# A change to a kernel

A Trainium2 kernel in raw Bass for eight cores. Each change is traced through the code before it is run; then its result is given, and at the end why.

## The inputs

From the reference program:

~~~python
kernel_name = 'mk_recurrent_d1_jaxref_r8_1c3831'
~~~

The reference program's inputs, by name, type and shape, before any split over the cores:

~~~text
L0_attn_x: float32 [32, 256, 128]
L0_attn_rel_pos: float32 [16, 256]
L0_attn_in_proj_w: float32 [384, 128]
L0_attn_in_proj_b: float32 [384]
L0_attn_out_w: float32 [128, 128]
L0_attn_out_b: float32 [128]
L0_attn_w1: float32 [512, 128]
L0_attn_b1: float32 [512]
L0_attn_w2: float32 [128, 512]
L0_attn_b2: float32 [128]
L0_attn_ln1_g: float32 [128]
L0_attn_ln1_b: float32 [128]
L0_attn_ln2_g: float32 [128]
L0_attn_ln2_b: float32 [128]
L0_ffn_W_r: float32 [128, 128]
L0_ffn_W_k: float32 [128, 128]
L0_ffn_W_v: float32 [128, 128]
L0_ffn_mu_r: float32 [128]
L0_ffn_mu_k: float32 [128]
~~~

## The kernel

This version passes the check below. Parts that the changes do not touch are left out, as marked.

~~~python
from contextlib import ExitStack
import numpy as np
import concourse.bass as bass
from concourse import mybir
CORES = 8
ALL_BATCHES, SEQ, EMB, HEADS = 32, 256, 128, 16
BATCHES = ALL_BATCHES // CORES
PAIRS = BATCHES // 2
LAST, LATE = BATCHES - 1, BATCHES - 2
HEAD_DIM = EMB // HEADS
TILE = 128
TT = SEQ // TILE
HIDDEN = 4 * EMB
FT = HIDDEN // TILE
EPS = 1e-5
BOTH_SCALE, BOTH_OFFSET = 1 + EPS, EPS * EPS
MASKED = -1e30
QSCALE = HEAD_DIM ** -0.5
PARTS = 3
STACK = PARTS * (PARTS + 1) // 2 * HEAD_DIM
HALF = HEADS // 2
GROUP = 4
GROUPS = HEADS // GROUP
ALL_GROUPS = BATCHES * GROUPS
SCORES = TILE + SEQ
UNITS = 3
SQUARE = 32
TURN_LAG = 1
VALUE_LAG = 2
CHAIN = 9
THIRD_BY_SCALAR = (0, 3, 5, 8, 9, 10, 13, 14)
WARM_PRODUCTS = 10
C_ID = 0
C_WQ = C_ID + EMB
C_WK_ATT = C_WQ + EMB
C_BQ = C_WK_ATT + EMB
C_BK = C_BQ + 1
C_G1 = C_BK + 1
C_L1 = C_G1 + 1
C_G2 = C_L1 + 1
C_L2 = C_G2 + 1
C_MR = C_L2 + 1
C_MK = C_MR + 1
C_BV = C_MK + 1
C_B1 = C_BV + 1
C_MIX = C_B1 + FT
C_WV_ATT = C_MIX
C_WR = C_WV_ATT + EMB
C_WK = C_WR + EMB
C_WV = C_WK + EMB
C_MLP = C_WV + EMB
C_WO = C_MLP
C_W1 = C_WO + EMB
C_W2 = C_W1 + HIDDEN
C_BO = C_W2 + HIDDEN
C_B2 = C_BO + EMB
C_ALL = C_B2 + EMB
F32 = mybir.dt.float32
BF16 = mybir.dt.bfloat16
ALU = mybir.AluOpType
ACT = mybir.ActivationFunctionType
LOWS = [2] + [1] * (BATCHES - 1)
XH_BANK = ["psP0", "psB2", "psP1", "psP0"]
XN0_BANK = ["psP1", "psO", "psB2", "psO"]
Q_BANK = ["psB0", "psP0", "psB0", "psP1"]
K_BANK = ["psB1", "psA1", "psB1", "psP0"]
V_BANK = ["psB2", "psO"]
MIX_K_BANK = ["psP1", "psP1"]
MIX_R_BANK = ["psP0", "psP1"]
MIX_Y_BANK = ["psP0", "psP1"]
LATE_BANK = {(LAST, "attend"): "psB0", (LAST, "middle"): "psB1", (LATE, "middle"): "psB2"}
BIAS_BANK = "psP1"
LAST_UP_BANK = ["psA0", "psA1", "psB0", "psB2"]
LAST_DOWN_BANK = ["psO", "psB1"]
def group_heads(grp):
    return [grp // 2 * HALF + 2 * j + grp % 2 for j in range(GROUP)]
def head_of(n):
    return n // HEADS, group_heads(n % HEADS // GROUP)[n % GROUP]
def first_step(b):
    return (b + 1) * GROUPS - 1 + VALUE_LAG
def gated_block(nc, x, consts, rel_qk, out):
    parts_dram = nc.dram_tensor("parts_dram", (BATCHES, 2, PARTS, HEAD_DIM, HEADS, SEQ), BF16).ap()
    with ExitStack() as ctx:
        def sb(name, shape, dt=F32):
            return ctx.enter_context(nc.sbuf_tensor(name, shape, dt))
        def sem(name):
            return ctx.enter_context(nc.semaphore(name))
        cst = sb("cst", [128, C_ALL])
        ident = cst[:, C_ID:C_ID + EMB]
        wqs = sb("wqs", [128, EMB])
        bqs = sb("bqs", [128, 1])
        neghalf = sb("neghalf", [128, 2, BATCHES, TT])
        warm = sb("warm", [128, 1])
        idle = sb("idle", [128, 512], BF16)
        relA = sb("relA", [128, HEADS, SEQ])
        xin = sb("xin", [128, BATCHES, TT, EMB])
        stats = sb("stats", [128, BATCHES, TT, 6])
        mv = sb("mv", [128, BATCHES, TT, 2])
        lna = sb("lna", [128, 2, BATCHES, TT])
        rstd = sb("rstd", [128, 2, BATCHES, TT])
        negmean = sb("negmean", [128, BATCHES, TT])
        xn0 = sb("xn0", [128, BATCHES, TT, EMB])
        xh = sb("xh", [128, 2, TT, EMB])
        xn0T = sb("xn0T", [128, BATCHES, SEQ + 1])
        xn1T = sb("xn1T", [128, BATCHES, SEQ])
        rest = sb("rest", [128, 2, 2, SEQ])
        parts = sb("parts", [128, 2, PARTS, 2, SEQ], BF16)
        vst = sb("vst", [128, BATCHES, TT, HEADS, 32])
        dx = sb("dx", [128, 2, SEQ])
        xrT = sb("xrT", [128, 2, SEQ])
        xkT = sb("xkT", [128, 2, SEQ])
        krelu = sb("krelu", [128, 2 * SEQ])
        thr = sb("thr", [128, PAIRS, 2 * SEQ])
        thy = sb("thy", [128, 2 * SEQ])
        gate = sb("gate", [128, BATCHES, SEQ])
        qst = sb("qst", [STACK, BATCHES, HEADS, SEQ], BF16)
        kst = sb("kst", [STACK, BATCHES, HEADS, SEQ], BF16)
        score = sb("score", [128, 2, GROUP, SCORES])
        negmax = sb("negmax", [128, ALL_GROUPS * GROUP, TT])
        prob = sb("prob", [128, 2, UNITS, 512])
        heads = sb("heads", [128, 2, SEQ // SQUARE, 2, 2, HEAD_DIM])
        rsum = sb("rsum", [128, 2, SEQ // SQUARE, 2])
        on = sb("on", [128, SEQ // SQUARE, 2, 2, HEAD_DIM])
        bo = sb("bo", [128, EMB])
        onT = sb("onT", [128, SEQ])
        xb = sb("xb", [128, TT, EMB])
        x1 = sb("x1", [128, 2, TT, EMB])
        x1b = sb("x1b", [128, TT, EMB])
        gated = sb("gated", [128, TT, EMB])
        base = sb("base", [128, 2, TT, EMB])
        stats2 = sb("stats2", [128, TT, 6])
        mv2 = sb("mv2", [128, TT, 2])
        lnb = sb("lnb", [128, 3, TT])
        xh2 = sb("xh2", [128, TT, EMB])
        xmT = sb("xmT", [128, SEQ])
        hT = sb("hT", [128, FT, SEQ])
        gy = sb("gy", [128, TT, EMB])
        yo = sb("yo", [128, 2, TT, EMB])
        bank = {name: ctx.enter_context(nc.psum_tensor(name, [128, 512], F32))
                for name in ("psA0", "psA1", "psB0", "psB1", "psB2", "psO", "psP0", "psP1")}
        s_x = [sem(f"s_xin{b}") for b in range(BATCHES)]
        s_cqk, s_cmix, s_cmlp = sem("s_cqk"), sem("s_cmix"), sem("s_cmlp")
        s_relA = [sem(f"s_relA{h}") for h in range(2)]
        s_wq, s_fill, s_vfill, s_idle = sem("s_wq"), sem("s_fill"), sem("s_vfill"), sem("s_idle")
        s_stats, s_mv, s_lna, s_rstd = sem("s_stats"), sem("s_mv"), sem("s_lna"), sem("s_rstd")
        s_negmean, s_xh = sem("s_negmean"), sem("s_xh")
        s_xn0 = [sem(f"s_xnorm{b}") for b in range(BATCHES)]
        s_xTps, s_xn1T, s_xn0T = sem("s_xTps"), sem("s_xn1T"), sem("s_xn0T")
        s_qps, s_kaps, s_hi_q, s_hi = sem("s_qps"), sem("s_kaps"), sem("s_hi_q"), sem("s_hi")
        s_rest, s_mid = sem("s_rest"), sem("s_mid")
        s_low = [sem(f"s_low{b}") for b in range(BATCHES)]
        s_pout = [sem(f"s_pout{c}") for c in range(PARTS)]
        s_once = [sem(f"s_once{b}") for b in range(BATCHES)]
        s_stack = [sem(f"s_stack{b}") for b in range(BATCHES)]
        s_vps, s_v = sem("s_vps"), sem("s_v")
        s_dx, s_xk, s_xr = sem("s_dx"), sem("s_xk"), sem("s_xr")
        s_kps, s_krelu, s_kact = sem("s_kps"), sem("s_krelu"), sem("s_kact")
        s_rps, s_thr, s_yps, s_y2 = sem("s_rps"), sem("s_thr"), sem("s_yps"), sem("s_y2")
        s_thy, s_gate = sem("s_thy"), sem("s_gate")
        s_sps, s_max, s_turned, s_prob = sem("s_sps"), sem("s_max"), sem("s_turned"), sem("s_prob")
        s_less01, s_less2, s_less3 = sem("s_less01"), sem("s_less2"), sem("s_less3")
        s_pv, s_heads, s_rsum, s_on = sem("s_pv"), sem("s_heads"), sem("s_rsum"), sem("s_on")
        s_onT, s_attps, s_bvps, s_bo = sem("s_onT"), sem("s_attps"), sem("s_bvps"), sem("s_bo")
        s_xb, s_x1, s_st2, s_mv2 = sem("s_xb"), sem("s_x1"), sem("s_st2"), sem("s_mv2")
        s_var2, s_ln2, s_mean2 = sem("s_var2"), sem("s_ln2"), sem("s_mean2")
        s_xh2, s_x1b = sem("s_xh2"), sem("s_x1b")
        s_x2Tps, s_xmT, s_upps = sem("s_x2Tps"), sem("s_xmT"), sem("s_upps")
        s_h, s_hv = sem("s_h"), sem("s_hv")
        s_dnps, s_gy, s_gated, s_base = sem("s_dnps"), sem("s_gy"), sem("s_gated"), sem("s_base")
        s_halves = sem("s_halves")
        s_yo = [sem(f"s_yo{b}") for b in range(BATCHES)]
        s_out = [sem(f"s_out{b}") for b in range(BATCHES)]
        def col(c):
            return cst[:, c:c + 1]
        def spread(c):
            return cst[:, c:c + EMB].unsqueeze(1).to_broadcast([128, TT, EMB])
        def chains(s):
            return [(b, s - first_step(b)) for b in range(BATCHES) if 0 <= s - first_step(b) <= CHAIN]
        def chain_bank(b, job):
            late_bank = LATE_BANK.get((b, job))
            swap = b % 2 ^ (job == "up1")
            return late_bank or f"psP{swap}"
        block = ctx.enter_context(nc.Block())
        @block.sync
        def _(sp):
            xv = x.rearrange("b (t p) e -> b p t e", p=TILE)
            ov = out.rearrange("b (t p) e -> b p t e", p=TILE)
            def load_rel(h):
                heads = slice(h * HALF, (h + 1) * HALF)
                sp.dma_start(relA[:, heads], rel_qk[:, heads]).then_inc(s_relA[h], 16)
            def store_parts(b):
                last_rows = slice(STACK - HEAD_DIM, STACK)
                for c, (made, value) in enumerate(((s_hi, b + 1), (s_mid, 2 * b + 2), (s_low[b], LOWS[b]))):
                    sp.wait_ge(made, value)
                    stored = slice(0, 1) if c == PARTS - 1 else slice(0, 2)
                    sp.dma_start(parts_dram[b, stored, c].rearrange("i d h q -> (d h) i q"),
                                 parts[:, b % 2, c, stored]).then_inc(s_pout[c], 16)
                    if c == 0:
                        sp.dma_start(qst[last_rows, b], parts[:, b % 2, c, 0]).then_inc(s_once[b], 16)
                    if c == PARTS - 1:
                        sp.dma_start(kst[last_rows, b], parts[:, b % 2, c, 1]).then_inc(s_once[b], 16)
            def load_stack(b):
                def rows(c):
                    first = c * PARTS * HEAD_DIM
                    return slice(first, first + (PARTS - c) * HEAD_DIM)
                for c in range(PARTS - 1):
                    sp.wait_ge(s_pout[c], 16 * (b + 1))
                    part = parts_dram[b, 1, c:c + 1].rearrange("c d h q -> c d (h q)")
                    sp.dma_start(kst[rows(c), b], part.to_broadcast(
                        [PARTS - c, HEAD_DIM, HEADS * SEQ])).then_inc(s_stack[b], 16)
                for c in reversed(range(PARTS - 1)):
                    sp.wait_ge(s_pout[PARTS - 1 - c], 16 * (b + 1))
                    sp.dma_start(qst[rows(c), b], parts_dram[b, 0, 0:PARTS - c].rearrange(
                        "c d h q -> (c d) (h q)")).then_inc(s_stack[b], 16)
            def store_out(b):
                sp.wait_ge(s_yo[b], 1)
                sp.dma_start(ov[b], yo[:, b % 2]).then_inc(s_out[b], 16)
            def store_half(b, t):
                sp.wait_ge(s_halves, t + 1)
                sp.dma_start(ov[b, :, t], yo[:, b % 2, t]).then_inc(s_out[b], 16)
            sp.dma_start(xin[:, 0], xv[0]).then_inc(s_x[0], 16)
            sp.dma_start(cst[:, 0:C_MIX], consts[:, 0:C_MIX]).then_inc(s_cqk, 16)
            for b in range(1, BATCHES):
                sp.dma_start(xin[:, b], xv[b]).then_inc(s_x[b], 16)
            sp.dma_start(cst[:, C_MIX:C_MLP], consts[:, C_MIX:C_MLP]).then_inc(s_cmix, 16)
            load_rel(0)
            store_parts(0)
            load_stack(0)
            store_parts(1)
            load_rel(1)
            load_stack(1)
            sp.dma_start(cst[:, C_MLP:C_ALL], consts[:, C_MLP:C_ALL]).then_inc(s_cmlp, 16)
            for b in range(2, BATCHES):
                store_parts(b)
                load_stack(b)
            for b in range(LAST):
                store_out(b)
            for t in range(TT):
                store_half(LAST, t)
            for b in range(BATCHES):
                sp.wait_ge(s_out[b], 16 * TT if b == LAST else 16)
        @block.gpsimd
        def _(pool):
            def power(b0, b1, n):
                pool.wait_ge(s_lna, n)
                nc.gpsimd.tensor_tensor(rstd[:, :, b0:b1], lna[:, :, b0:b1], neghalf[:, :, b0:b1],
                                        ALU.pow).then_inc(s_rstd, 1)
            def norm0(b):
                pool.wait_ge(s_rstd, min(b + 2, 4))
                pool.wait_ge(s_negmean, min(b + 1, 3))
                for t in range(TT):
                    ins = nc.gpsimd.tensor_scalar(xn0[:, b, t], xin[:, b, t], negmean[:, b, t:t + 1],
                                                  rstd[:, 0, b, t:t + 1], ALU.add, ALU.mult)
                ins.then_inc(s_xn0[b], 1)
            def low(b):
                pool.wait_ge(s_mid, 2 * b + 2)
                if b >= 2:
                    pool.wait_ge(s_pout[2], 16 * (b - 1))
                    pool.wait_ge(s_once[b - 2], 16 * 2)
                nc.gpsimd.tensor_tensor(parts[:, b % 2, 2], rest[:, b % 2], parts[:, b % 2, 1],
                                        ALU.subtract).then_inc(s_low[b], 1)
            def differences(p):
                pool.wait_ge(s_xn0T, 2 * p + 2)
                if p:
                    pool.wait_ge(s_xk, p)
                    pool.wait_ge(s_xr, p)
                both = slice(2 * p, 2 * p + 2)
                nc.gpsimd.tensor_tensor(dx[:], xn0T[:, both, 1:SEQ + 1], xn0T[:, both, 0:SEQ],
                                        ALU.subtract).then_inc(s_dx, 1)
            def square(p):
                pool.wait_ge(s_krelu, p + 1)
                nc.gpsimd.tensor_tensor(krelu[:], krelu[:], krelu[:], ALU.mult).then_inc(s_kact, 1)
            def less_max(g):
                pool.wait_ge(s_max, GROUP * g + 2)
                for t, keys in enumerate((slice(0, TILE), slice(TILE, SCORES))):
                    rows = score[:, g % 2, 0:2, keys]
                    top = negmax[:, GROUP * g:GROUP * g + 2, t].unsqueeze(2).to_broadcast(list(rows.shape))
                    ins = nc.gpsimd.tensor_tensor(rows, top, rows, ALU.subtract)
                ins.then_inc(s_less01, 1)
            def residual(b):
                pool.wait_ge(s_bo, 1)
                pool.wait_ge(s_xn0[b], 1)
                if b:
                    pool.wait_ge(s_x1, TT * b)
                bias = bo[:].unsqueeze(1).to_broadcast([128, TT, EMB])
                nc.gpsimd.tensor_tensor(xb[:], xn0[:, b], bias, ALU.add).then_inc(s_xb, 1)
            def power2(b):
                pool.wait_ge(s_var2, b + 1)
                nc.gpsimd.tensor_tensor(lnb[:, 1], lnb[:, 0], neghalf[:, 0, 0], ALU.pow).then_inc(s_ln2, 1)
            def norm2(b):
                nc.gpsimd.tensor_scalar(lnb[:, 2], mv2[:, :, 0], -1.0, 1.0, ALU.mult, ALU.mult).then_inc(s_mean2, 1)
                pool.wait_ge(s_ln2, b + 1)
                pool.wait_ge(s_mean2, b + 1)
                if b:
                    pool.wait_ge(s_x2Tps, b)
                for t in range(TT):
                    ins = nc.gpsimd.tensor_scalar(xh2[:, t], x1[:, b % 2, t], lnb[:, 2, t:t + 1],
                                                  lnb[:, 1, t:t + 1], ALU.add, ALU.mult)
                ins.then_inc(s_xh2, 1)
            def without_down(b):
                pool.wait_ge(s_cmlp, 16)
                nc.gpsimd.tensor_tensor(x1b[:], x1[:, b % 2], spread(C_B2), ALU.add).then_inc(s_x1b, 1)
                pool.wait_ge(s_x1b, b + 1)
                pool.wait_ge(s_gate, b // 2 + 1)
                nc.gpsimd.tensor_tensor(gated[:], x1b[:], gate[:, b].rearrange("p (t e) -> p t e", t=TT),
                                        ALU.mult).then_inc(s_gated, 1)
                pool.wait_ge(s_gated, b + 1)
                nc.gpsimd.tensor_tensor(base[:, b % 2], gated[:], xin[:, b], ALU.add).then_inc(s_base, 1)
            def finish(b):
                pool.wait_ge(s_gy, b + 1)
                pool.wait_ge(s_base, b + 1)
                if b >= 2:
                    pool.wait_ge(s_out[b - 2], 16)
                nc.gpsimd.tensor_tensor(yo[:, b % 2], gy[:], base[:, b % 2], ALU.add).then_inc(s_yo[b], 1)
            nc.gpsimd.memset(neghalf[:], -0.5).then_inc(s_fill, 1)
            nc.gpsimd.memset(xn0T[:, :, 0:1], 0.0).then_inc(s_fill, 1)
            nc.gpsimd.memset(vst[:, 1:BATCHES], 0.0).then_inc(s_fill, 1)
            pool.wait_ge(s_fill, 3)
            pool.wait_ge(s_vfill, 1)
            for i in (1, 0):
                pool.wait_ge(s_lna, 1)
                nc.gpsimd.tensor_tensor(rstd[:, i, 0], lna[:, i, 0], neghalf[:, i, 0], ALU.pow).then_inc(s_rstd, 1)
            for gg in range(2):
                column = vst[:].rearrange("p s t (m g) w -> p (s t m) g w", g=2)[:, :, gg, 16 + 8 * gg:17 + 8 * gg]
                nc.gpsimd.memset(column, 1.0).then_inc(s_fill, 1)
            power(1, 2, 2)
            norm0(1)
            power(2, BATCHES, 3)
            norm0(2)
            norm0(3)
            differences(0)
            low(1)
            low(2)
            for s in range(ALL_GROUPS):
                if s == 2:
                    square(0)
                if s == 7:
                    square(1)
                less_max(s)
                if s == 2:
                    differences(1)
                if s == 3:
                    low(3)
                for b, at in chains(s):
                    if at == 1:
                        residual(b)
                    if at == 3 and b < LATE:
                        power2(b)
                        norm2(b)
                    if at == 6:
                        without_down(b)
                    if at == 8:
                        finish(b)
            power2(LATE)
            residual(LAST)
            finish(LATE - 1)
            power2(LAST)
            without_down(LATE)
            without_down(LAST)
            finish(LATE)
        @block.scalar
        def _(act):
            def turned(b):
                act.wait_ge(s_xTps, 2 * b + 1)
                nc.scalar.activation(xn1T[:, b], bank[XH_BANK[b]][:, 0:SEQ], ACT.Identity, scale=col(C_G1),
                                     bias=col(C_L1)).then_inc(s_xn1T, 1)
            def turned0(b):
                act.wait_ge(s_xTps, 2 * b + 2)
                nc.scalar.activation(xn0T[:, b, 1:SEQ + 1], bank[XN0_BANK[b]][:, 0:SEQ],
                                     ACT.Copy).then_inc(s_xn0T, 1)
            def high(b):
                act.wait_ge(s_qps, b + 1)
                if b >= 2:
                    act.wait_ge(s_pout[0], 16 * (b - 1))
                    act.wait_ge(s_once[b - 2], 16 * 2)
                nc.scalar.activation(parts[:, b % 2, 0, 0], bank[Q_BANK[b]][:, 0:SEQ], ACT.Identity,
                                     bias=bqs[:]).then_inc(s_hi_q, 1)
                act.wait_ge(s_kaps, b + 1)
                nc.scalar.activation(parts[:, b % 2, 0, 1], bank[K_BANK[b]][:, 0:SEQ], ACT.Identity,
                                     bias=col(C_BK)).then_inc(s_hi, 1)
            def middle(b):
                if b >= 2:
                    act.wait_ge(s_pout[1], 16 * (b - 1))
                for i in range(2):
                    act.wait_ge(s_rest, 2 * b + i + 1)
                    nc.scalar.activation(parts[:, b % 2, 1, i], rest[:, b % 2, i], ACT.Copy).then_inc(s_mid, 1)
            def values(p):
                act.wait_ge(s_vps, p + 1)
                dst = vst[:, 2 * p:2 * p + 2].rearrange("p s t h w -> p (s t h w)")
                dst = bass.AP(dst.tensor, dst.offset,
                              [list(dst.ap[0]), [64, 2 * TT * HEADS // 2], [32 + HEAD_DIM, 2], [1, HEAD_DIM]])
                nc.scalar.activation(dst, bank[V_BANK[p]][:].rearrange("p (m g w) -> p m g w", g=2, w=HEAD_DIM),
                                     ACT.Copy).then_inc(s_v, 1)
            def relu_k(p):
                act.wait_ge(s_kps, p + 1)
                if p:
                    act.wait_ge(s_yps, p)
                nc.scalar.activation(krelu[:], bank[MIX_K_BANK[p]][:], ACT.Relu, scale=0.5).then_inc(s_krelu, 1)
            def tanh_r(p):
                act.wait_ge(s_rps, p + 1)
                nc.scalar.activation(thr[:, p], bank[MIX_R_BANK[p]][:], ACT.Tanh, scale=0.5).then_inc(s_thr, 1)
            def tanh_y(p):
                act.wait_ge(s_y2, p + 1)
                if p:
                    act.wait_ge(s_gate, p)
                nc.scalar.activation(thy[:], thr[:, p], ACT.Tanh).then_inc(s_thy, 1)
            def less_max(g, j, done):
                n = GROUP * g + j
                act.wait_ge(s_max, n + 1)
                for t, keys in enumerate((slice(0, TILE), slice(TILE, SCORES))):
                    rows = score[:, g % 2, j, keys]
                    ins = nc.scalar.activation(rows, rows, ACT.Identity, scale=-1.0, bias=negmax[:, n, t:t + 1])
                ins.then_inc(done, 1)
            def exponentiate(g, i):
                act.wait_ge(s_turned, GROUP * g + (2 if i == 0 else GROUP))
                if g >= 2:
                    act.wait_ge(s_pv, g - 1)
                nc.scalar.activation(prob[:, g % 2, i], bank[f"psB{i}"][:], ACT.Exp).then_inc(s_prob, 1)
            def take_middle(b):
                act.wait_ge(s_x2Tps, b + 1)
                if b:
                    act.wait_ge(s_upps, 2 * b)
                nc.scalar.activation(xmT[:], bank[chain_bank(b, "middle")][:, 0:SEQ], ACT.Identity, scale=col(C_G2),
                                     bias=col(C_L2)).then_inc(s_xmT, 1)
            def hidden(b, i):
                act.wait_ge(s_upps, 2 * b + i + 1)
                if b:
                    act.wait_ge(s_dnps, b)
                ps = bank[chain_bank(b, f"up{i}")]
                for j in range(2):
                    k = 2 * i + j
                    ins = nc.scalar.activation(hT[:, k], ps[:, j * SEQ:(j + 1) * SEQ], ACT.Relu, bias=col(C_B1 + k))
                ins.then_inc(s_h, 1)
            act.wait_ge(s_fill, 1)
            nc.scalar.activation(warm[:], neghalf[:, 0, 0, 0:1], ACT.Exp)
            act.wait_ge(s_cqk, 16)
            turned(0)
            act.wait_ge(s_wq, 1)
            high(0)
            turned(1)
            middle(0)
            turned0(0)
            turned0(1)
            high(1)
            turned(2)
            middle(1)
            turned(3)
            high(2)
            turned0(2)
            turned0(3)
            middle(2)
            for s in range(ALL_GROUPS):
                g = s - TURN_LAG
                if s == 0:
                    relu_k(0)
                for b, at in chains(s):
                    if at == 6:
                        hidden(b, 1)
                if g >= 0:
                    exponentiate(g, 0)
                    exponentiate(g, 1)
                if s == 0:
                    tanh_r(0)
                if s == 7:
                    tanh_r(1)
                for b, at in chains(s):
                    if at == 4:
                        take_middle(b)
                if g >= 0:
                    exponentiate(g, 2)
                if s == 0:
                    act.wait_ge(s_fill, 5)
                    values(0)
                    values(1)
                    high(3)
                if s == 1:
                    middle(3)
                if s == 6:
                    tanh_y(0)
                if s == 10:
# ... lines 481 to 503 left out
        def _(dve):
            def token_stats(b):
                dve.wait_ge(s_x[b], 16)
                for t in range(TT):
                    ins = nc.vector.bn_stats(stats[:, b, t], xin[:, b, t])
                ins.then_inc(s_stats, 1)
            def token_means(b):
                dve.wait_ge(s_stats, b + 1)
                for t in range(TT):
                    ins = nc.vector.bn_aggr(mv[:, b, t], stats[:, b, t])
                ins.then_inc(s_mv, 1)
            def norm_args(b0, b1):
                dve.wait_ge(s_mv, b1)
                v = mv[:, b0:b1, :, 1]
                nc.vector.tensor_scalar(lna[:, 1, b0:b1], v, BOTH_SCALE, BOTH_OFFSET, ALU.mult, ALU.add)
                nc.vector.tensor_scalar(lna[:, 0, b0:b1], v, EPS, None, ALU.add).then_inc(s_lna, 1)
                nc.vector.tensor_scalar(negmean[:, b0:b1], mv[:, b0:b1, :, 0], -1.0, None,
                                        ALU.mult).then_inc(s_negmean, 1)
            def norm1(b):
                if b >= 2:
                    dve.wait_ge(s_xTps, 2 * (b - 2) + 1)
                for t in range(TT):
                    ins = nc.vector.tensor_scalar(xh[:, b % 2, t], xin[:, b, t], mv[:, b, t, 0:1],
                                                  rstd[:, 1, b, t:t + 1], ALU.subtract, ALU.mult)
                ins.then_inc(s_xh, 1)
            def remainder(b):
                if b >= 2:
                    dve.wait_ge(s_low[b - 2], LOWS[b - 2])
                dve.wait_ge(s_wq, 1)
                dve.wait_ge(s_hi_q, b + 1)
                nc.vector.scalar_tensor_tensor(out=rest[:, b % 2, 0], in0=bank[Q_BANK[b]][:, 0:SEQ], scalar=bqs[:],
                                               in1=parts[:, b % 2, 0, 0], op0=ALU.add,
                                               op1=ALU.subtract).then_inc(s_rest, 1)
                dve.wait_ge(s_hi, b + 1)
                nc.vector.scalar_tensor_tensor(out=rest[:, b % 2, 1], in0=bank[K_BANK[b]][:, 0:SEQ], scalar=col(C_BK),
                                               in1=parts[:, b % 2, 0, 1], op0=ALU.add,
                                               op1=ALU.subtract).then_inc(s_rest, 1)
            def mix(p, dst, c, done, used):
                both = slice(2 * p, 2 * p + 2)
                dve.wait_ge(s_dx, p + 1)
                if p:
                    dve.wait_ge(used, p)
                nc.vector.scalar_tensor_tensor(out=dst[:], in0=dx[:], scalar=col(c), in1=xn0T[:, both, 0:SEQ],
                                               op0=ALU.mult, op1=ALU.add).then_inc(done, 1)
            def product(p):
                dve.wait_ge(s_yps, p + 1)
                dve.wait_ge(s_thr, p + 1)
                nc.vector.scalar_tensor_tensor(out=thr[:, p], in0=thr[:, p], scalar=1.0, in1=bank[MIX_Y_BANK[p]][:],
                                               op0=ALU.add, op1=ALU.mult).then_inc(s_y2, 1)
            def gates(p):
                dve.wait_ge(s_thy, p + 1)
                nc.vector.scalar_tensor_tensor(out=gate[:, 2 * p:2 * p + 2].rearrange("p b n -> p (b n)"), in0=thy[:],
                                               scalar=1.0, in1=thr[:, p], op0=ALU.add, op1=ALU.mult).then_inc(s_gate, 1)
            def row_max(n):
                b, h = head_of(n)
                ps = bank[f"psA{n % 2}"]
                if b == 0 and n % (HEADS // 2) == 0:
                    dve.wait_ge(s_relA[h // HALF], 16)
                if n >= 2 * GROUP:
                    dve.wait_ge(s_turned, n - 2 * GROUP + 1)
                dve.wait_ge(s_sps, n + 1)
                for t, keys in enumerate((slice(0, TILE), slice(TILE, SCORES))):
                    ins = nc.vector.tensor_tensor_reduce(
                        out=score[:, n // GROUP % 2, n % GROUP, keys], in0=ps[:, keys],
# ... lines 568 to 570 left out
            def less_max(g, j, done):
                n = GROUP * g + j
                dve.wait_ge(s_max, n + 1)
                for t, keys in enumerate((slice(0, TILE), slice(TILE, SCORES))):
                    rows = score[:, g % 2, j, keys]
                    ins = nc.vector.tensor_scalar(rows, rows, negmax[:, n, t:t + 1], -1.0, ALU.subtract, ALU.mult)
                ins.then_inc(done, 1)
            def turn_heads(b, u):
                dve.wait_ge(s_pv, b * GROUPS + 2 * (u + 1))
                nc.vector.transpose(heads[:, u].rearrange("p n i g w -> p (n i g w)"),
                                    bank["psO"][:, u * SEQ:(u + 1) * SEQ]).then_inc(s_heads, 1)
            def normalise(b, u):
                dve.wait_ge(s_heads, 2 * b + u + 1)
                nc.vector.reciprocal(rsum[:, u], heads[:, u, :, 1, :, 0]).then_inc(s_rsum, 1)
                dve.wait_ge(s_rsum, 2 * b + u + 1)
                nc.vector.tensor_tensor(
                    on[:, :, u], heads[:, u, :, 0],
                    rsum[:, u].unsqueeze(3).to_broadcast([128, SEQ // SQUARE, 2, HEAD_DIM]), ALU.mult).then_inc(s_on, 1)
            def turn_back(b):
                dve.wait_ge(s_on, 2 * b + 2)
                if b:
                    dve.wait_ge(s_attps, b)
                nc.vector.transpose(onT[:], on[:].rearrange("p n u g w -> p (n u g w)")).then_inc(s_onT, 1)
            def add_biases():
                dve.wait_ge(s_bvps, 1)
                nc.vector.tensor_tensor(bo[:], bank[BIAS_BANK][:, 0:EMB], cst[:, C_BO:C_BO + EMB],
                                        ALU.add).then_inc(s_bo, 1)
# ... lines 598 to 616 left out
            def norm2(b):
                dve.wait_ge(s_ln2, b + 1)
                dve.wait_ge(s_x2Tps, b)
                for t in range(TT):
                    ins = nc.vector.tensor_scalar(xh2[:, t], x1[:, b % 2, t], mv2[:, t, 0:1], lnb[:, 1, t:t + 1],
                                                  ALU.subtract, ALU.mult)
                ins.then_inc(s_xh2, 1)
            def relu(k, ps):
                return nc.vector.tensor_scalar(hT[:, k], ps, col(C_B1 + k), 0.0, ALU.add, ALU.max)
            def gate_down(b):
                dve.wait_ge(s_dnps, b + 1)
                dve.wait_ge(s_gate, b // 2 + 1)
                if b:
                    dve.wait_ge(s_yo[b - 1], 1)
                ps = bank[chain_bank(b, "down")]
                nc.vector.tensor_tensor(gy[:], ps[:, 0:SEQ].rearrange("p (t e) -> p t e", t=TT),
                                        gate[:, b].rearrange("p (t e) -> p t e", t=TT), ALU.mult).then_inc(s_gy, 1)
            nc.vector.memset(idle[:], 0.0).then_inc(s_idle, 1)
            nc.vector.memset(vst[:, 0], 0.0).then_inc(s_vfill, 1)
            token_stats(0)
            token_means(0)
# ... lines 638 to 659 left out
            for i in range(2):
                dve.wait_ge(s_mid, i + 1)
                nc.vector.tensor_tensor(parts[:, 0, 2, i], rest[:, 0, i], parts[:, 0, 1, i],
                                        ALU.subtract).then_inc(s_low[0], 1)
            dve.wait_ge(s_rstd, 4)
# ... lines 665 to 732 left out
            for t in range(TT):
                dve.wait_ge(s_gy, LAST + t + 1)
                nc.vector.tensor_tensor(yo[:, LAST % 2, t], gy[:, t], base[:, LAST % 2, t],
                                        ALU.add).then_inc(s_halves, 1)
        @block.tensor
        def _(pe):
            released = {}
            def claim(name, *by):
                for done, value in released.get(name, ()):
                    pe.wait_ge(done, value)
                released[name] = by
                return bank[name]
            def turn(dst, src):
                return nc.tensor.transpose(dst, src, ident)
            def weights(c, n=EMB):
                return cst[:, c:c + n]
            def keep_warm(n):
                for _ in range(n):
                    nc.tensor.matmul(bank["psA0"][:], idle[:, 0:128], idle[:], start=True, stop=True)
            def turn_tokens(b):
                ps = claim(XH_BANK[b], (s_xn1T, b + 1))
                pe.wait_ge(s_xh, b + 1)
                for t in range(TT):
                    ins = turn(ps[:, t * TILE:(t + 1) * TILE], xh[:, b % 2, t])
                ins.then_inc(s_xTps, 1)
                ps = claim(XN0_BANK[b], (s_xn0T, b + 1))
                pe.wait_ge(s_xn0[b], 1)
                for t in range(TT):
                    ins = turn(ps[:, t * TILE:(t + 1) * TILE], xn0[:, b, t])
                ins.then_inc(s_xTps, 1)
            def project_qk(b):
                q_bank, k_bank = claim(Q_BANK[b], (s_rest, 2 * b + 1)), claim(K_BANK[b], (s_rest, 2 * b + 2))
                pe.wait_ge(s_xn1T, b + 1)
                nc.tensor.matmul(q_bank[:, 0:SEQ], wqs[:], xn1T[:, b], start=True, stop=True).then_inc(s_qps, 1)
                nc.tensor.matmul(k_bank[:, 0:SEQ], weights(C_WK_ATT), xn1T[:, b], start=True,
                                 stop=True).then_inc(s_kaps, 1)
            def project_v(p):
                ps = claim(V_BANK[p], (s_v, p + 1))
                for n in range(2 * TT):
                    b, t = 2 * p + n // TT, n % TT
                    ins = nc.tensor.matmul(ps[:, n * EMB:(n + 1) * EMB], xn1T[:, b, t * TILE:(t + 1) * TILE],
                                           weights(C_WV_ATT), start=True, stop=True)
                ins.then_inc(s_vps, 1)
            def mix_k(p):
                ps = claim(MIX_K_BANK[p], (s_krelu, p + 1))
                pe.wait_ge(s_xk, p + 1)
                nc.tensor.matmul(ps[:], weights(C_WK), xkT[:], start=True, stop=True).then_inc(s_kps, 1)
            def mix_r(p):
                ps = claim(MIX_R_BANK[p], (s_thr, p + 1))
                pe.wait_ge(s_xr, p + 1)
                for n in range(2 * TT):
                    ins = nc.tensor.matmul(ps[:, n * EMB:(n + 1) * EMB],
                                           xrT[:, n // TT, n % TT * TILE:(n % TT + 1) * TILE], weights(C_WR),
                                           start=True, stop=True)
                ins.then_inc(s_rps, 1)
            def mix_y(p):
                ps = claim(MIX_Y_BANK[p], (s_y2, p + 1))
                pe.wait_ge(s_kact, p + 1)
                for n in range(2 * TT):
                    ins = nc.tensor.matmul(ps[:, n * EMB:(n + 1) * EMB], krelu[:, n * TILE:(n + 1) * TILE],
                                           weights(C_WV), start=True, stop=True)
                ins.then_inc(s_yps, 1)
            def scores(n):
                b, h = head_of(n)
                ps = claim(f"psA{n % 2}", (s_max, n + 1))
                if n % HEADS == 0:
                    pe.wait_ge(s_stack[b], 16 * 2 * (PARTS - 1))
                    pe.wait_ge(s_once[b], 16 * 2)
                nc.tensor.matmul(ps[:, 0:TILE], qst[:, b, h, 0:TILE], kst[:, b, h, 0:TILE], start=True, stop=True)
                nc.tensor.matmul(ps[:, TILE:SCORES], qst[:, b, h, TILE:SEQ], kst[:, b, h, :], start=True,
                                 stop=True).then_inc(s_sps, 1)
            def turn_scores(n):
                g, j = n // GROUP, n % GROUP
                if j == 0:
                    claim("psB0", (s_prob, UNITS * g + 1))
                    claim("psB2", (s_prob, UNITS * g + 3))
                    pe.wait_ge(s_less01, g + 1)
                if j == 2:
                    claim("psB1", (s_prob, UNITS * g + 2))
                    pe.wait_ge(s_less2, g + 1)
                if j == 3:
                    pe.wait_ge(s_less3, g + 1)
                rows = score[:, g % 2, j]
                first = bank[f"psB{j // 2}"][:, j % 2 * SEQ:(j % 2 + 1) * SEQ]
                for t in range(TT):
                    turn(first[:, t * TILE:(t + 1) * TILE], rows[:, t * TILE:(t + 1) * TILE])
                turn(bank["psB2"][:, j * TILE:(j + 1) * TILE], rows[:, SEQ:SCORES]).then_inc(s_turned, 1)
            def weigh_values(g):
                b, grp = g // GROUPS, g % GROUPS
                u, gg = grp // 2, grp % 2
                if grp == 0:
                    claim("psO", (s_heads, 2 * b + 2))
                    pe.wait_ge(s_v, b // 2 + 1)
                pe.wait_ge(s_prob, UNITS * (g + 1))
                for kt in range(TT):
                    for j in range(GROUP):
                        w = vst[:, b, kt, group_heads(grp)[j], :]
                        if kt == 0:
                            o = bank["psO"][32 * j:32 * j + 32, u * SEQ:(u + 1) * SEQ]
                            pr = prob[:, g % 2, j // 2, (j % 2) * SEQ:(j % 2 + 1) * SEQ]
                        else:
                            o = bank["psO"][32 * j:32 * j + 32, u * SEQ + TILE:(u + 1) * SEQ]
                            pr = prob[:, g % 2, 2, j * TILE:(j + 1) * TILE]
                        ins = nc.tensor.matmul(o, w, pr, start=(gg == 0 and kt == 0), stop=(gg == 1 and kt == 1),
                                               skip_group_check=True)
                ins.then_inc(s_pv, 1)
            def weigh_bias():
                ps = claim(BIAS_BANK, (s_bo, 1))
                pe.wait_ge(s_cmlp, 16)
                nc.tensor.matmul(ps[:, 0:EMB], col(C_BV).to_broadcast([128, TILE]), weights(C_WO), start=True,
                                 stop=True).then_inc(s_bvps, 1)
            def attend(b):
                ps = claim(chain_bank(b, "attend"), (s_x1, TT * (b + 1)))
                pe.wait_ge(s_onT, b + 1)
                pe.wait_ge(s_cmlp, 16)
                for t in range(TT):
                    ins = nc.tensor.matmul(ps[:, t * EMB:(t + 1) * EMB], onT[:, t * TILE:(t + 1) * TILE],
                                           weights(C_WO), start=True, stop=True)
                ins.then_inc(s_attps, 1)
            def turn_middle(b):
                ps = claim(chain_bank(b, "middle"), (s_xmT, b + 1))
                pe.wait_ge(s_xh2, b + 1)
                for t in range(TT):
                    ins = turn(ps[:, t * TILE:(t + 1) * TILE], xh2[:, t])
                ins.then_inc(s_x2Tps, 1)
            def up(b, i):
                for j in range(2):
                    up_part(b, i, j)
            def up_part(b, i, j):
                name = chain_bank(b, f"up{i}")
                if j == 0:
                    claim(name, (s_h, 2 * b + i + 1))
                    pe.wait_ge(s_xmT, b + 1)
                k = 2 * i + j
                ins = nc.tensor.matmul(bank[name][:, j * SEQ:(j + 1) * SEQ], weights(C_W1 + k * TILE), xmT[:],
                                       start=True, stop=True)
                if j == 1:
                    ins.then_inc(s_upps, 1)
            def down_half(b, t):
                name = chain_bank(b, "down")
                ps = claim(name, (s_gy, b + 1)) if t == 0 else bank[name]
                for k in range(FT):
                    if k % 2 == 0:
                        pe.wait_ge(s_h, 2 * b + k // 2 + 1)
                    ins = nc.tensor.matmul(ps[:, t * EMB:(t + 1) * EMB], hT[:, k, t * TILE:(t + 1) * TILE],
                                           weights(C_W2 + k * EMB), start=(k == 0), stop=(k == FT - 1))
                if t == TT - 1:
                    ins.then_inc(s_dnps, 1)
            def last_up(k):
                ps = claim(LAST_UP_BANK[k])
                pe.wait_ge(s_xmT, BATCHES)
                nc.tensor.matmul(ps[:, 0:SEQ], weights(C_W1 + k * TILE), xmT[:], start=True,
                                 stop=True).then_inc(s_upps, 1)
            def last_down(k):
                done = k // 2 + 1
                if k % 2 == 0:
                    pe.wait_ge(s_h, 2 * LAST + done)
                else:
                    pe.wait_ge(s_hv, done)
                for t in range(TT):
                    ins = nc.tensor.matmul(bank[LAST_DOWN_BANK[t]][:, 0:EMB], hT[:, k, t * TILE:(t + 1) * TILE],
                                           weights(C_W2 + k * EMB), start=(k == 0), stop=(k == FT - 1))
                    if k == FT - 1:
                        ins.then_inc(s_dnps, 1)
# ... lines 897 to 977 left out
def kernel(**inputs):
# ... lines 979 to 981 left out
    def t(w):
        return np.ascontiguousarray(w.T)
    def row(v):
        return np.tile(v[None, :], (128, 1))
    def column(v):
        return v[:, None]
    order = np.arange(EMB).reshape(HEADS, HEAD_DIM).T.reshape(-1)
    w_q, w_k, w_v = a["L0_attn_in_proj_w"].reshape(3, EMB, EMB)
    b_q, b_k, b_v = a["L0_attn_in_proj_b"].reshape(3, EMB)
    turned = np.arange(EMB).reshape(2, GROUP, 2, HEAD_DIM).transpose(1, 0, 2, 3).reshape(-1)
    w2 = t(a["L0_attn_w2"]).reshape(FT, TILE, EMB).transpose(1, 0, 2).reshape(TILE, HIDDEN)
    consts = np.ascontiguousarray(np.concatenate([
# ... lines 994 to 998 left out
        t(a["L0_attn_out_w"])[turned], t(a["L0_attn_w1"]), w2, row(a["L0_attn_out_b"]), row(a["L0_attn_b2"])], axis=1))
    rel = np.concatenate([np.full((HEADS, TILE), MASKED, np.float32), a["L0_attn_rel_pos"][:, :SEQ]], axis=1)
    i, j = np.arange(TILE)[:, None], np.arange(SEQ)[None, :]
    rel_qk = np.ascontiguousarray(rel[:, TILE + (SEQ - TILE) + i - j].transpose(1, 0, 2))
# ... lines 1003 to 1005 left out
    args = [nc.dram_tensor("in_x", (BATCHES, SEQ, EMB), F32, kind="ExternalInput").ap()]
    args += [nc.dram_tensor(name, v.shape, F32, kind="ExternalInput").ap() for name, v in shared.items()]
    args.append(nc.dram_tensor("out_0", (BATCHES, SEQ, EMB), F32, kind="ExternalOutput").ap())
# ... lines 1009 to 1013 left out
~~~

## The check

Each version is built for the chip and then run in the instruction-level simulator with its race detector on. The run must end, and the outputs must be finite and agree with the reference within bounds. A version can fail by a data race, a semaphore race, a deadlock, NaN or inf, wrong values, a read of memory that it has not written, or a refusal by the build. The simulator fills memory that was never written with NaN and refuses most reads of bytes that still belong to an earlier tile.

## Change 1, to the kernel above

~~~diff
--- before.py
+++ after.py
@@ -19,6 +19,7 @@
 PARTS = 3
 STACK = PARTS * (PARTS + 1) // 2 * HEAD_DIM
 HALF = HEADS // 2
+SLOTS = 2
 GROUP = 4
 GROUPS = HEADS // GROUP
 ALL_GROUPS = BATCHES * GROUPS
@@ -113,8 +114,8 @@
         thr = sb("thr", [128, PAIRS, 2 * SEQ])
         thy = sb("thy", [128, 2 * SEQ])
         gate = sb("gate", [128, BATCHES, SEQ])
-        qst = sb("qst", [STACK, BATCHES, HEADS, SEQ], BF16)
-        kst = sb("kst", [STACK, BATCHES, HEADS, SEQ], BF16)
+        qst = sb("qst", [128, SLOTS, HEADS, SEQ], BF16)
+        kst = sb("kst", [128, SLOTS, HEADS, SEQ], BF16)
         score = sb("score", [128, 2, GROUP, SCORES])
         negmax = sb("negmax", [128, ALL_GROUPS * GROUP, TT])
         prob = sb("prob", [128, 2, UNITS, 512])
@@ -152,6 +153,7 @@
         s_pout = [sem(f"s_pout{c}") for c in range(PARTS)]
         s_once = [sem(f"s_once{b}") for b in range(BATCHES)]
         s_stack = [sem(f"s_stack{b}") for b in range(BATCHES)]
+        s_zero = [sem(f"s_zero{slot}") for slot in range(SLOTS)]
         s_vps, s_v = sem("s_vps"), sem("s_v")
         s_dx, s_xk, s_xr = sem("s_dx"), sem("s_xk"), sem("s_xr")
         s_kps, s_krelu, s_kact = sem("s_kps"), sem("s_krelu"), sem("s_kact")
@@ -196,9 +198,12 @@
                     sp.dma_start(parts_dram[b, stored, c].rearrange("i d h q -> (d h) i q"),
                                  parts[:, b % 2, c, stored]).then_inc(s_pout[c], 16)
                     if c == 0:
-                        sp.dma_start(qst[last_rows, b], parts[:, b % 2, c, 0]).then_inc(s_once[b], 16)
+                        sp.wait_ge(s_zero[b % SLOTS], 2)
+                        if b >= SLOTS:
+                            sp.wait_ge(s_sps, HEADS * (b - 1))
+                        sp.dma_start(qst[last_rows, b % SLOTS], parts[:, b % 2, c, 0]).then_inc(s_once[b], 16)
                     if c == PARTS - 1:
-                        sp.dma_start(kst[last_rows, b], parts[:, b % 2, c, 1]).then_inc(s_once[b], 16)
+                        sp.dma_start(kst[last_rows, b % SLOTS], parts[:, b % 2, c, 1]).then_inc(s_once[b], 16)
             def load_stack(b):
                 def rows(c):
                     first = c * PARTS * HEAD_DIM
@@ -206,11 +211,11 @@
                 for c in range(PARTS - 1):
                     sp.wait_ge(s_pout[c], 16 * (b + 1))
                     part = parts_dram[b, 1, c:c + 1].rearrange("c d h q -> c d (h q)")
-                    sp.dma_start(kst[rows(c), b], part.to_broadcast(
+                    sp.dma_start(kst[rows(c), b % SLOTS], part.to_broadcast(
                         [PARTS - c, HEAD_DIM, HEADS * SEQ])).then_inc(s_stack[b], 16)
                 for c in reversed(range(PARTS - 1)):
                     sp.wait_ge(s_pout[PARTS - 1 - c], 16 * (b + 1))
-                    sp.dma_start(qst[rows(c), b], parts_dram[b, 0, 0:PARTS - c].rearrange(
+                    sp.dma_start(qst[rows(c), b % SLOTS], parts_dram[b, 0, 0:PARTS - c].rearrange(
                         "c d h q -> (c d) (h q)")).then_inc(s_stack[b], 16)
             def store_out(b):
                 sp.wait_ge(s_yo[b], 1)
@@ -314,16 +319,18 @@
                 nc.gpsimd.tensor_tensor(yo[:, b % 2], gy[:], base[:, b % 2], ALU.add).then_inc(s_yo[b], 1)
             nc.gpsimd.memset(neghalf[:], -0.5).then_inc(s_fill, 1)
             nc.gpsimd.memset(xn0T[:, :, 0:1], 0.0).then_inc(s_fill, 1)
-            nc.gpsimd.memset(vst[:, 1:BATCHES], 0.0).then_inc(s_fill, 1)
-            pool.wait_ge(s_fill, 3)
-            pool.wait_ge(s_vfill, 1)
+            for stack in (qst, kst):
+                nc.gpsimd.memset(stack[:, 1].rearrange("p h q -> p (h q)").bitcast(F32), 0.0).then_inc(s_zero[1], 1)
             for i in (1, 0):
                 pool.wait_ge(s_lna, 1)
                 nc.gpsimd.tensor_tensor(rstd[:, i, 0], lna[:, i, 0], neghalf[:, i, 0], ALU.pow).then_inc(s_rstd, 1)
+            nc.gpsimd.memset(vst[:, 1:BATCHES], 0.0).then_inc(s_fill, 1)
+            power(1, 2, 2)
+            pool.wait_ge(s_fill, 3)
+            pool.wait_ge(s_vfill, 1)
             for gg in range(2):
                 column = vst[:].rearrange("p s t (m g) w -> p (s t m) g w", g=2)[:, :, gg, 16 + 8 * gg:17 + 8 * gg]
                 nc.gpsimd.memset(column, 1.0).then_inc(s_fill, 1)
-            power(1, 2, 2)
             norm0(1)
             power(2, BATCHES, 3)
             norm0(2)
@@ -433,6 +440,8 @@
                 ins.then_inc(s_h, 1)
             act.wait_ge(s_fill, 1)
             nc.scalar.activation(warm[:], neghalf[:, 0, 0, 0:1], ACT.Exp)
+            for stack in (qst, kst):
+                nc.scalar.memzero(stack[:, 0].rearrange("p h q -> p (h q)").bitcast(F32)).then_inc(s_zero[0], 1)
             act.wait_ge(s_cqk, 16)
             turned(0)
             act.wait_ge(s_wq, 1)
@@ -794,12 +803,13 @@
                 ins.then_inc(s_yps, 1)
             def scores(n):
                 b, h = head_of(n)
+                slot = b % SLOTS
                 ps = claim(f"psA{n % 2}", (s_max, n + 1))
                 if n % HEADS == 0:
                     pe.wait_ge(s_stack[b], 16 * 2 * (PARTS - 1))
                     pe.wait_ge(s_once[b], 16 * 2)
-                nc.tensor.matmul(ps[:, 0:TILE], qst[:, b, h, 0:TILE], kst[:, b, h, 0:TILE], start=True, stop=True)
-                nc.tensor.matmul(ps[:, TILE:SCORES], qst[:, b, h, TILE:SEQ], kst[:, b, h, :], start=True,
+                nc.tensor.matmul(ps[:, 0:TILE], qst[:, slot, h, 0:TILE], kst[:, slot, h, 0:TILE], start=True, stop=True)
+                nc.tensor.matmul(ps[:, TILE:SCORES], qst[:, slot, h, TILE:SEQ], kst[:, slot, h, :], start=True,
                                  stop=True).then_inc(s_sps, 1)
             def turn_scores(n):
                 g, j = n // GROUP, n % GROUP
~~~

### Trace

1. Hunks in diff order.
- `SLOTS = 2` is added.
- `qst` and `kst` go from `[48, 4, 16, 256]` to `[128, 2, 16, 256]` BF16.
- Semaphores `s_zero[0]`, `s_zero[1]` are added.
- `store_parts`: the `last_rows` DMAs use `b % SLOTS`, with waits on `s_zero` and, from b = 2, on `s_sps`.
- `load_stack`: destinations use `b % SLOTS`.
- Pool preamble: two memsets of slot 1. The memset of `vst[:, 1:BATCHES]`, `wait_ge(s_fill, 3)` and `wait_ge(s_vfill, 1)` move below the first powers, and `power(1, 2, 2)` moves up.
- ACT preamble: two `memzero` of slot 0.
- `scores`: `slot` indexes both operands, over 128 partitions.

2. Space. Each stack falls from 4·16·256·2 = 32 KiB to 16 KiB per partition. Growth in partition count costs no bytes per partition, so space shrinks by 32 KiB.

3. Do the 48 used rows plus the zeros cover all 128 contracted rows? HEAD_DIM is 8. `rows(0)` is 0–23, `rows(1)` is 24–39, `last_rows` is 40–47. The clears take `stack[:, 0]` and `stack[:, 1]` over all 128 partitions, so rows 48–127 hold zero in both operands and add 0·0. The bitcast of 4096 BF16 elements gives 2048 F32 words, and a zero word is two BF16 zeros. No NaN enters the product.

4. Can a stack DMA land before a clear? For b = 0, sync runs `sp.wait_ge(s_zero[0], 2)` before its first `qst` write; the `kst` write and `load_stack(0)` come later on that queue. ACT is the only incrementer of `s_zero[0]`, twice. For b = 1 the same holds with `s_zero[1]` from Pool, also twice. The PE reaches rows 48–127 only after `s_once[b]` ≥ 32, whose DMAs were issued after those waits. Ordered.

5. Slot reuse. At b = 2, sync waits `s_sps` ≥ 16·1 = 16 before overwriting slot 0; scores 0–15 are batch 0. At b = 3 it waits for 32, which ends batch 1 in slot 1. Only the second matmul of a head increments, but the Trainium skill's TensorE page says matmuls start and complete in program order, so the first is finished too. `kst` writes and `load_stack` follow the wait in the queue. Slot reuse is covered.

6. Could these sync waits form a cycle? Batch 0's scores need `s_stack[0]` and `s_once[0]`, and later work for batch 0 needs `s_cmlp`; all those DMAs are issued before `store_parts(2)`. `high(3)` needs `s_pout[0]` ≥ 32 and `s_once[1]` ≥ 32, both from `store_parts(1)`. `middle(3)` and `low(3)` need `s_pout[1]`, `s_pout[2]` ≥ 32, again from batch 1. Scores 32–47 need stack 2, which needs only 16 scores; scores 48–63 need stack 3, which needs 32. `store_out(0)` now waits behind `load_stack(3)`, but `finish(2)`, the first user of `s_out[0]`, is at Pool's end. No cycle among printed lines; the PE's main loop is left out.

7. ACT clears. They stand after `act.wait_ge(s_fill, 1)` and before `turned(0)`, and wait on nothing more. Slot 0 is SBUF, which ScalarE may write with 4-byte elements. The Trainium skill does not say how `memzero` is lowered there; nothing printed condemns it.

8. Pool counts. `s_fill` reaches 1 at `neghalf`, 2 at the `xn0T` column, 3 at `vst`, then 4 and 5 at the columns of ones. `wait_ge(s_fill, 3)` and `wait_ge(s_vfill, 1)` still precede the column memsets, so ones cannot be overtaken by zeros. ACT's `act.wait_ge(s_fill, 5)` before `values(0)` still means all five. `differences(0)`, which reads the `xn0T` column, also stays below that wait.

9. Which other readers stood behind the moved `pool.wait_ge(s_fill, 3)`? Formerly the loop `for i in (1, 0)` did, and it reads `neghalf[:, i, 0]`, written by Pool's own `nc.gpsimd.memset(neghalf[:], -0.5).then_inc(s_fill, 1)`. Now the sequence is: memset `neghalf`, memset the column, two slot clears, `pool.wait_ge(s_lna, 1)`, then `pow` with `neghalf`. Is the memset's completion known at that point?

10. The wait on `s_lna` ≥ 1 comes from DVE's `norm_args`, fed by `s_x[0]`, `s_stats` and `s_mv`; no printed line on that path waits on `s_fill`. ACT does wait for `s_fill` ≥ 1, but nothing printed hands that on to Pool before the `pow`; DVE's lines between `token_means(0)` and the low parts are left out. `power(1, 2, 2)` waits `s_lna` ≥ 2 only, and it too reads `neghalf` above the `s_fill` wait. So up to three reads follow a Pool write with no semaphore between.

11. Does Pool's queue order close it? The skill's GPSIMD page says completion gates only what waits on the semaphore and does not hold back the next Pool instruction. It ties the measured stale read to partitions of another core. Here the access is partition to the same partition, so each Q7 core reads what it wrote itself, with two long memsets between; on silicon the value is very likely right. A detector that orders by semaphores is stricter: the kernel carries waits for exactly such same-partition pairs on Pool, as with `pool.wait_ge(s_x1b, b + 1)`, `s_gated` and `s_mean2`. The `neghalf` pair has lost its counterpart.

12. Remaining place: `norm0(1)` waits `s_rstd` ≥ 3, made of two increments from the loop and one from `power(1, 2, 2)`. The order and counts are unchanged, and a later `s_fill` wait still precedes it.

13. Weighing. Stack slots, zeros, counts and queue order hold. The open point is the read of `neghalf` by the first `pow`, whose only ordering wait moved below it. If the detector asks for a semaphore between Pool write and read, that unordered pair is met early, before any output. If it takes Pool as in order for the same partitions, the version should pass. A data race is the likelier forecast.

Verdict before the run: it fails with a data race (chance of passing: 39 in 100).

### Result

The version failed with a data race.

~~~text
RaceCondition: Single-core race (core 0)
READ(neghalf) without proper synchronization with prior op WRITE(neghalf) which is Pool instruction #5, but this READ is only synchronized with Pool instructions through #4.
Prior Instruction I-147 :  PL Memset out=[dt.float32@neghalf_set:[[16, 128], [1, 16]]] mode=Const constant=3204448256  update:S[s_fill]++1
Current Instruction I-152 :  PL TensorTensor wait:S[s_lna]>=1 out=[dt.float32@rstd_set+8:[[16, 128], [1, 2]]] in=[dt.float32@lna_set+8:[[16, 128], [1, 2]], dt.float32@neghalf_set+8:[[16, 128], [1, 2]]] op=AluOpType.pow  update:S[s_rstd]++1
~~~

## Trying a fix

Steps 9 to 11 found it: I-147 is the `neghalf` memset, Pool instruction #5, and I-152 the first `pow`, whose only wait is `s_lna` ≥ 1. A wait on `s_fill` must stand above that loop, where it covers `power(1, 2, 2)` too.

~~~diff
--- before.py
+++ after.py
@@ -322,4 +322,5 @@
             for stack in (qst, kst):
                 nc.gpsimd.memset(stack[:, 1].rearrange("p h q -> p (h q)").bitcast(F32), 0.0).then_inc(s_zero[1], 1)
+            pool.wait_ge(s_fill, 2)
             for i in (1, 0):
                 pool.wait_ge(s_lna, 1)
~~~

At the new wait two `s_fill` increments have been issued, both by Pool memsets, so a count of 2 is reachable and includes the `neghalf` write; every later increment is issued after the wait. The later waits for 3 and 5 keep their meaning. The risk left is a second fault hidden by the first, in the `memzero` clears or the left-out PE loop. The slot waits recount cleanly, so a pass is likely. Chance of passing: 88 in 100.

The patched version passed the check.

The run confirms that the wait orders the `neghalf` reads and that this check meets no second fault; the patched version was not run on a chip. The patch cures the fault and keeps the whole change. The count of 2 also takes in the `xn0T` column memset, which `pow` does not read. The wait could also stand just above the two slot clears.

## Why change 1 failed

The rule comes from the message: the detector wants synchronization, by a wait, direct or by way of another engine, or by an explicit drain, that shows a Pool write complete before a later Pool read of the same bytes. The GPSIMD page of the Trainium skill says that consecutive Pool instructions are no barrier between Q7 cores. Before the change `pool.wait_ge(s_fill, 3)`, above the loop, protected these reads.

On a chip harm is unlikely: all operands are full 128-partition tensors starting at partition 0, so each Q7 core reads what it wrote, with two slot memsets between. The page documents stale reads across cores.

The trace in hindsight. Steps 9 to 11 decided it. The `s_fill` counts of step 8, the `s_sps` thresholds 16 and 32 of step 5 and the row ranges of step 3 recount correctly. Of the "up to three reads" of step 10, only the two in the loop hold; the one in `power(1, 2, 2)` is ordered by way of DVE, which waits `s_rstd` ≥ 1 before the `norm_args(1, 2)` that raises `s_lna` to 2. Steps 6 and 10 leaned in part on left-out lines and said so. The patched version settles, for the simulator, the doubts over `memzero`, the slot reuse and the sync waits. Step 11's chip remark, "very likely right", was not run.

To carry over. When a wait in a Pool preamble is moved below other instructions, list every read and every overwrite it stood in front of, including those of bytes set by Pool's own memsets, and find the remaining wait that covers each.
